# A change to a kernel

A Trainium2 kernel in raw Bass. Each change is traced through the code before it is run; then its result is given, and at the end why.

## The inputs

From the reference program:

~~~python
kernel_name = 'mk_adaln_ffn_d1_seqx_r4_cbbf86'
_drawn_inputs = setup_inputs
def setup_inputs(seed: int=0):
    np.random.seed(seed)
    _w = jnp.asarray
    def _rec_inputs():
        import jax
        import jax.numpy as jnp
        _rk = jax.random.key(seed)
        x = -7.109e-05 + 0.9999 * jax.random.normal(jax.random.fold_in(_rk, 1), (64, 64, 1024), jnp.float32)
        _lenS = 64 - jax.random.randint(jax.random.fold_in(_rk, 7), (64,), 0, max(1, 64 // 4) + 1, jnp.int32)
        _lenS2 = 64 - jax.random.randint(jax.random.fold_in(_rk, 8), (64,), 0, max(1, 64 // 4) + 1, jnp.int32)
        itok_B_0_15 = jax.random.randint(jax.random.fold_in(_rk, 11), (64,), 0, 16, jnp.int32)
        return (x, itok_B_0_15)
    x, itok_B_0_15 = _rec_inputs()
    def _L0_cond_setup():
        import jax, jax.numpy as jnp
        import numpy as np
        B, C, T = (64, 64, 1024)
        S, D = (16, 64)
        key = jax.random.key(seed)
        k1, k2, k3 = jax.random.split(key, 3)
        x = jax.random.normal(k1, (B, C, T), dtype=jnp.float32)
        condition = jax.random.randint(k2, (B,), 0, S, dtype=jnp.int64)
        bound = float(np.sqrt(6.0 / C))
        weights = jax.random.uniform(k3, (S, C, D), dtype=jnp.float32, minval=-bound, maxval=bound)
        return {'x': x, 'condition': condition, 'weights': weights}
    _L0_cond_all = _L0_cond_setup()
    _L0_cond_in = {k: v for k, v in _L0_cond_all.items() if k in ('weights',)}
    del _L0_cond_all
    def _L0_ffn_setup():
        import jax, jax.numpy as jnp
        import numpy as np
        NUM_EXPERTS = 4
        HIDDEN = 1024
        RANK = 8
        ALPHA = 8.0
        SCALE = ALPHA / RANK
        key = jax.random.key(seed)
        ks = jax.random.split(key, 6)
        B, T, H, E, R = (4, 1024, HIDDEN, NUM_EXPERTS, RANK)
        x = jax.random.normal(ks[0], (B, T, H), dtype=jnp.float32)
        W_up = jax.random.normal(ks[1], (H, H), dtype=jnp.float32) / np.sqrt(H)
        gate_w = jax.random.normal(ks[2], (E, H), dtype=jnp.float32) / np.sqrt(H)
        expert_bias = jnp.zeros((E,), dtype=jnp.float32)
        lora_A = jax.random.normal(ks[3], (E, R, H), dtype=jnp.float32) / np.sqrt(H)
        lora_B = jax.random.normal(ks[4], (E, H, R), dtype=jnp.float32) * 0.01
        return {'x': x, 'W_up': W_up, 'gate_w': gate_w, 'expert_bias': expert_bias, 'lora_A': lora_A, 'lora_B': lora_B}
    _L0_ffn_all = _L0_ffn_setup()
    _L0_ffn_in = {k: v for k, v in _L0_ffn_all.items() if k in ('W_up', 'gate_w', 'expert_bias', 'lora_A', 'lora_B')}
    del _L0_ffn_all
    return {'x': x, 'itok_B_0_15': itok_B_0_15, 'L0_cond_weights': _L0_cond_in['weights'], 'L0_ffn_W_up': _L0_ffn_in['W_up'], 'L0_ffn_gate_w': _L0_ffn_in['gate_w'], 'L0_ffn_expert_bias': _L0_ffn_in['expert_bias'], 'L0_ffn_lora_A': _L0_ffn_in['lora_A'], 'L0_ffn_lora_B': _L0_ffn_in['lora_B']}
def setup_inputs(seed=0):
    import zlib
    import numpy as np
    out = dict(_drawn_inputs(seed))
    spreads = {'L0_ffn_expert_bias': (0.0, 0.1)}
    factors = {}
    for name, (base, spread) in spreads.items():
        noise = np.random.default_rng([zlib.crc32(name.encode()), seed]).standard_normal(out[name].shape)
        drawn = base * np.exp(spread * noise) if base else spread * noise
        out[name] = jnp.asarray(drawn.astype(out[name].dtype))
    for name, factor in factors.items():
        out[name] = (out[name] * factor).astype(out[name].dtype)
    return out
~~~

## The kernel

This version passes the check below. Parts that the changes do not touch are left out, as marked.

~~~python
import concourse.bass as bass
from concourse import mybir
from contextlib import ExitStack
def adaln_ffn_kernel(
    nc: bass.Bass,
    x: bass.AP,
    cond_index: bass.AP,
    cond_weights: bass.AP,
    w_up: bass.AP,
    gate_w: bass.AP,
    expert_bias: bass.AP,
    lora_a: bass.AP,
    lora_b: bass.AP,
    out: bass.AP,
):
# ... lines 16 to 21 left out
    B, C, T = x.shape
    S, _, D = cond_weights.shape
    O, _ = w_up.shape
    E, R, _ = lora_a.shape
    P = 128
    KC = T // P
    OC = O // P
    KH = KC // 2
    OH = OC // 2
    HALF = T // 2
    ER = E * R
    GC = E + ER
    BANK = 512
    QUARTER = BANK // 2
    STRIP = 32
    BLOCKS = B // 4
    WARM_UP = 62
    ROUTE_STEPS = 7
    assert C == D and 2 * D == P and HALF == BANK and O == T and BLOCKS % 2 == 0
# ... lines 41 to 44 left out
    WIDE = BANK + GC
    ctx = ExitStack()
    with ctx:
        def sb(name, shape, dt):
            return ctx.enter_context(nc.sbuf_tensor(name, shape, dt))
        def banks(name, n):
            return ctx.enter_context(nc.psum_tensor(name, [P, n, BANK], fp32))
        def sem(name):
            return ctx.enter_context(nc.semaphore(name))
# ... lines 54 to 57 left out
        w_raw = raw.enter_context(nc.sbuf_tensor("w_raw", [P, OH, T], fp32))
        raw.close()
        for op in ("s1", "s4", "s3", "a22", "a11", "a12", "s2"):
            hl[op] = sb("hl_" + op, [P, 2, KH, P], fp32r)
        z_parts = sb("z_parts", [P, 4, ER], fp32)
        z_t = [sb(f"z_t{t}", [P, P], fp32r) for t in range(2)]
        ident = sb("ident", [P, P], fp32)
        zeros = sb("zeros", [P, P], fp32)
        cond_pair = sb("cond_pair", [P, 4, P], fp32)
        x_sb = sb("x_sb", [P, 4, T], fp32)
        lora_b_hl = sb("lora_b_hl", [P, O], fp32r)
        def weight(op):
            return sb("w_" + op, [P, 2, KH, WIDE if op in ROUTED else BANK], fp32r)
# ... lines 71 to 85 left out
        router_sb = early.enter_context(nc.sbuf_tensor("router_sb", [GC, T], fp32))
# ... lines 87 to 90 left out
        rebuilt_b22 = middle.enter_context(nc.sbuf_tensor("rebuilt_b22", [P, 2, 2, 2, QUARTER], fp32))
# ... lines 92 to 102 left out
        gate_diff = sb("gate_diff", [P, KH, GC], fp32)
        bias_sb = sb("bias_sb", [P, GC], fp32)
        partial = sb("partial", [P, GC], fp32)
        bank_x = banks("bank_x", 2)
        bank_y = banks("bank_y", 2)
        bank_b = banks("bank_b", 1)
        bank_c = banks("bank_c", 1)
        y_ps = banks("y_ps", 2)
# ... lines 111 to 146 left out
        quarter_sum = sem("quarter_sum")
        quarter_high = sem("quarter_high")
        quarter_low = sem("quarter_low")
        odd_high = sem("odd_high")
        odd_low = sem("odd_low")
        quarter_done = sem("quarter_done")
        quarter_out = sem("quarter_out")
        rebuilt = sem("rebuilt")
        fine_sum = sem("fine_sum")
        fine_high = sem("fine_high")
        fine_low = sem("fine_low")
        route_step = sem("route_step")
        z_turned = sem("z_turned")
        z_ready = sem("z_ready")
        delta11 = sem("delta11")
        delta12 = sem("delta12")
        delta21 = sem("delta21")
        delta22 = sem("delta22")
        c11_out = sem("c11_out")
        c12_out = sem("c12_out")
        c21_out = sem("c21_out")
        c12_left = sem("c12_left")
        c22_out = sem("c22_out")
        block = ctx.enter_context(nc.Block())
        PAIRS = BLOCKS // 2 - 1
        LAST = BLOCKS - 1
        def in_pairs(eng, even, odd):
            even(2, 0)
            odd(3, 0, False)
            with eng.Fori(0, PAIRS - 2) as group:
                even(group * 2 + 4, group + 1)
                odd(group * 2 + 5, group + 1, False)
# ... lines 179 to 185 stand in the diff
        def quarters(g, n):
            return 7 * g + QUARTER_AT[n]
        def wide(ap):
            return ap.rearrange("q (a n) -> q a n", a=2)
        def x_part(par, t, half):
            return x_sb[:, 2 * par + t, half * BANK:(half + 1) * BANK]
        TURNED, HIGH, LOW = 1, 2, 3
        FORMED = 1
        WEIGHT_OF = {"b11": "a11", "b21": "a12", "b22": "s4", 1: "s1", 2: "s2", 3: "s3", 4: "a22"}
        BANK_OF = {("b21", 0): (bank_b, 0), ("b11", 0): (bank_y, 0), ("b12", 0): (y_ps, 1),
                   ("b22", 0): (bank_x, 0), "gate": (bank_y, 1), ("b11", 1): (y_ps, 1),
                   ("b21", 1): (bank_x, 1), ("b12", 1): (bank_y, 1), ("b22", 1): (bank_x, 0),
                   ("b11", 2): (bank_y, 1), ("b12", 2): (y_ps, 0), ("b22", 2): (bank_c, 0),
                   ("b11", 3): (y_ps, 0), ("b12", 3): (y_ps, 1), ("b22", 3): (y_ps, 1), "lora0": (bank_c, 0),
                   "lora1": (bank_b, 0), ("b21", 2): (y_ps, 1), ("b21", 3): (y_ps, 0)}
        LAST_TURNED = ("b21", 3)
        FIRST_Y = [(0, 1), (0, 0), (1, 0), (1, 1), (2, 0), (3, 0), (3, 1), (2, 1)]
        FIRST_Y_BANK = [(y_ps, 0), (y_ps, 0), (bank_x, 0), (y_ps, 0), (bank_c, 0), (bank_b, 0), (bank_c, 0), (bank_b, 0)]
        Y_AT = {name: n + 1 for n, name in enumerate(FIRST_Y)}
        def bank_of(name):
            bank, n = BANK_OF[name]
            return bank[:, n, :]
        def first_y_bank(t, h):
            bank, n = FIRST_Y_BANK[Y_AT[t, h] - 1]
            return bank[:, n, :]
        def by_k(ap):
# ... lines 212 to 220 stand in the diff
            eng.wait_ge(t_stage[k][c], HIGH)
            eng.tensor_tensor(turn_target(WEIGHT_OF[k], c, 1), by_k(t_place(k, c)),
                              turn_target(WEIGHT_OF[k], c, 0).bitcast(fp32), ALU.subtract).then_inc(t_stage[k][c], 1)
        def columns(ap, n):
            return ap[:, n * QUARTER:(n + 1) * QUARTER]
        def two(ap):
            return ap.rearrange("q (k n) -> q k n", k=2)
        QUARTER_SUM = {5: q_sum[5][:, :], 6: q_sum[6][:, :], 3: columns(a22_even, 1), 7: columns(a22_even, 0)}
        REBUILT = {(k, n): rebuilt_b22[:, k, n, :, :] for k in range(2) for n in range(2)}
        FINE_SUM = {5: REBUILT[0, 0], 7: REBUILT[0, 1], 6: REBUILT[1, 1], 4: REBUILT[1, 0]}
        def weight_quarter(part, k, n):
            return w_of["a22"][:, part, 2 * k:2 * k + 2, n * QUARTER:(n + 1) * QUARTER]
        def fine_weight(n, part):
            return weight_quarter(part, 0, 1) if n == 4 else w_q[n][:, part, :, :]
        def low_operand(eng, op, src, q):
            eng.wait_ge(high[op], q + 1)
            eng.tensor_tensor(hl[op][:, 1, :, :], by_k(src[:, :]), hl[op][:, 0, :, :].bitcast(fp32), ALU.subtract)\
               .then_inc(low[op], 1)
        def turn_target(op, c, part):
            at = c * P + (GC if op in ROUTED and c >= 2 else 0)
            return w_of[op][:, part, :, at:at + P]
        def gate_target(op, part):
            return w_of[op][:, part, :, QUARTER:QUARTER + GC]
        def lora_columns(ap, h):
            return ap.rearrange("q (p j) -> q j p", j=OC)[:, h * OH:(h + 1) * OH, :]
        def add_s1(eng, q, second=a22):
            eng.wait_ge(y_summed, 4 * q + 4)
# ... lines 248 to 259 left out
        def _(sp):
            def load_pair(q, par, t):
                for b in range(2):
                    rows = slice(b * C, (b + 1) * C)
                    index = sp.value_load(index_sb[0:1, bass.ds(4 * q + 2 * t + b, 1)], min_val=0, max_val=S - 1)
                    sp.dma_start(cond_pair[rows, 2 * par + t, b * D:(b + 1) * D],
                                 cond_weights[bass.ds(index, 1), :, :].rearrange("s c d -> (s c) d"))\
                       .then_inc(pair_loaded[2 * par + t], 16)
            def load_first_pair(q, t):
                sp.wait_ge(index_loaded, 16)
                sp.wait_ge(pair_zero, 1)
                load_pair(q, q, t)
            def load_next_pair(q, par, t):
                sp.wait_ge(y_done, 4 * q + 2 * t - 6)
                load_pair(q, par, t)
            def load_w_up(row):
                c = row % OH
                if c >= 2:
                    for b in ("b11", "b21") if row < OH else ("b12", "b22"):
                        sp.wait_ge(piece_stage[b][c - 2], TURNED)
                sp.dma_start(w_raw[:, raw_slot(row), :], w_up[row * P:(row + 1) * P, :]).then_inc(w_up_loaded[row], 16)
# ... lines 281 to 283 left out
            sp.dma_start(x_sb[:, 0, :], x_pairs[0]).then_inc(x_loaded[0], 16)
            load_first_pair(0, 0)
            load_w_up(5)
            load_w_up(2)
            load_w_up(6)
            load_first_pair(0, 1)
            sp.dma_start(x_sb[:, 1, :], x_pairs[1]).then_inc(x_loaded[1], 16)
            load_w_up(3)
            load_w_up(7)
            sp.dma_start(lora_b_sb[:, :, :, :], lora_b.rearrange("e (p j) r -> p e j r", p=P)).then_inc(lora_b_loaded, 16)
            load_first_pair(1, 0)
            sp.dma_start(x_sb[:, 2, :], x_pairs[2]).then_inc(x_loaded[2], 16)
            load_first_pair(1, 1)
            sp.dma_start(x_sb[:, 3, :], x_pairs[3]).then_inc(x_loaded[3], 16)
            def store(q, par, t, half):
                sp.dma_start(out_pairs[2 * q + t, :, half * BANK:(half + 1) * BANK], x_part(par, t, half))\
                    .then_inc(stored[t], 16)
            def store_quarter(q, par, n):
                cols = slice(BANK + n * QUARTER, BANK + (n + 1) * QUARTER)
                sp.dma_start(out_pairs[2 * q, :, cols], x_sb[:, 2 * par, cols]).then_inc(stored[0], 16)
            def store_first_tile(q, par):
                sp.wait_ge(c11_out, q + 1)
                store(q, par, 0, 0)
                sp.wait_ge(c12_out, q + 1)
                store(q, par, 0, 1)
            def store_second_tile(q, par):
                sp.wait_ge(c21_out, q + 1)
                store(q, par, 1, 0)
# ... lines 312 to 324 stand in the diff
                    store_even_rest(q, g)
                    sp.wait_ge(c11_out, q + 1)
                    store(q, 1, 0, 0)
                    sp.wait_ge(c12_left, 1)
                    sp.wait_ge(p5_out, q + 1)
                    store_quarter(q, 1, 0)
                    store_second_tile(q, 1)
# ... lines 332 to 339 stand in the diff
                    store_first_tile(q, 1)
                    store_second_tile(q, 1)
            store_first_tile(0, 0)
# ... lines 343 to 348 stand in the diff
            sp.wait_ge(stored[0], 32 * BLOCKS + 16)
            sp.wait_ge(stored[1], 32 * BLOCKS)
        @block.gpsimd
        def _(pool):
            pool.memset(ident[:, :], 0.0).then_inc(ident_zero, 1)
            pool.wait_ge(ident_zero, 1)
            pool.affine_select(out=ident[:, :], in_=ident[:, :], compare_op=ALU.not_equal, fill=1.0,
                               base=0, pattern=[[-1, P]], channel_multiplier=1).then_inc(ident_done, 1)
            pool.memset(bias_sb[:, :], 0.0).then_inc(bias_zero, 1)
            pool.memset(cond_pair[:, :, :], 0.0).then_inc(pair_zero, 1)
            for e in range(E):
                pool.memset(rank_w[:, e:e + 1], float(E - e)).then_inc(const_done, 1)
            def spread_lora():
                pool.wait_ge(lora_b_copied, 1)
                pool.tensor_copy(lora_b4[:, :, 1, :], lora_b4[:, :, 0, :])
                pool.tensor_tensor(lora_b4[:, :, 2, :].rearrange("p j (e r) -> p j e r", e=E),
                                   lora_b_sb[:, :, :, :].rearrange("p e j r -> p j e r"),
                                   lora_b4[:, :, 0, :].rearrange("p j (e r) -> p j e r", e=E), ALU.subtract)\
                    .then_inc(lora_b_copied, 1)
                pool.wait_ge(lora_b_copied, 2)
                pool.tensor_copy(lora_b4[:, :, 3, :], lora_b4[:, :, 2, :]).then_inc(lora_b_copied, 1)
            low_sum(pool, 2, 0)
            low_operand(pool, "a12", a12, 0)
            low_operand(pool, "a11", a11, 0)
            low_sum(pool, 2, 1)
            add_s1(pool, 0)
            spread_lora()
            add_s2(pool, 0)
# ... lines 377 to 407 left out
            def even(q, g):
# ... lines 409 to 414 left out
                if isinstance(g, int) and g == 0:
# ... lines 416 to 435 left out
        def _(act):
            act.dma_start(index_sb[:, :], cond_index.rearrange("(a n) -> a n", a=1)).then_inc(index_loaded, 16)
            act.dma_start(router_sb[0:E, :], gate_w).then_inc(router_loaded, 16)
            act.dma_start(router_sb[E:GC, :], lora_a.rearrange("e r t -> (e r) t")).then_inc(router_loaded, 16)
# ... lines 440 to 442 left out
            def load_x(q, par, t):
                act.wait_ge(stored[t], 32 * (q - 1))
                act.dma_start(x_sb[:, 2 * par + t, :], x_pairs[2 * q + t]).then_inc(x_loaded[2 * par + t], 16)
# ... lines 446 to 474 left out
            def round_piece(b, c):
                act.wait_ge(piece_stage[b][c], TURNED)
                act.activation(turn_target(WEIGHT_OF[b], c, 0), by_k(bank_of((b, c))), ACT.Copy)\
                   .then_inc(piece_stage[b][c], 1)
            def copy_b12(c):
                act.wait_ge(piece_stage["b12"][c], TURNED)
                act.activation(b12_sb[:, c, :], bank_of(("b12", c)), ACT.Copy).then_inc(piece_stage["b12"][c], 1)
# ... lines 482 to 484 left out
            def round_gate():
                halves = bank_of("gate")[:, 0:KC * GC].rearrange("q (h k c) -> q h k c", h=2, c=GC)
# ... lines 487 to 495 left out
            def copy_lora(h):
                act.wait_ge(lora_stage[h], TURNED)
                act.activation(lora_columns(lora_b_hl[:, :], h), bank_of(f"lora{h}").rearrange("q (j p) -> q j p", p=P),
# ... lines 499 to 508 left out
            def move_z(q, par, t, bank):
                act.wait_ge(z_turned, 2 * q + t + 1)
                if not (isinstance(q, int) and q == 0):
# ... lines 512 to 514 left out
            act.activation(z_t[0][:, :], ident[:, :], ACT.Copy)
# ... lines 516 to 579 left out
            move_first_z(y_ps[:, 1, 0:P])
# ... lines 581 to 587 left out
            def round_even_a22(q, g):
                act.wait_ge(y_summed, 4 * q + 4)
                if isinstance(g, int) and g == 0:
                    act.wait_ge(product_done["a22"], 2)
                else:
                    act.wait_ge(quarter_done, quarters(g - 1, 4))
                act.activation(hl["a22"][:, 0, :, :], by_k(a22_even[:, :]), ACT.Copy).then_inc(high["a22"], 1)
            def round_odd_a22(q, g):
                act.wait_ge(quarter_done, quarters(g, 2))
# ... lines 597 to 603 left out
            def one(q):
# ... lines 605 to 607 left out
                load_x(q + 1, 0, 1)
                round_s4(q, True)
                round_s3(q, True)
                move_z(q, 1, 0, bank_c[:, 0, :])
                round_a11(q + 1, True)
                round_a12(q + 1, True)
                move_z(q, 1, 1, chains[0][:, 1, :])
            def even(q, g):
                load_x(q + 1, 1, 0)
                round_s1(q, True)
                round_s2(q, True)
                load_x(q + 1, 1, 1)
                round_s3(q, True)
                round_s4(q, True)
                round_even_a22(q, g)
                if isinstance(g, int) and g == 0:
                    round_fine(5)
                    round_fine(7)
                move_z(q, 0, 0, bank_c[:, 0, :])
                round_a11(q + 1, True)
                if isinstance(g, int) and g == 0:
                    act.wait_ge(product_done["a22"], 2)
                    act.wait_ge(rebuilt, 4)
                    round_fine(6)
                    round_fine(4)
                round_a12(q + 1, True)
                move_z(q, 0, 1, chains[1][:, 1, :])
            def odd(q, g, closing):
# ... lines 636 to 641 stand in the diff
                round_quarter(3, g)
                round_quarter(7, g)
                round_s4(q, True)
                round_s3(q, True)
                round_odd_a22(q, g)
                move_z(q, 1, 0, y_ps[:, 1, :])
                if not closing:
                    round_a11(q + 1, True)
                    round_a12(q + 1, True)
                move_z(q, 1, 1, chains[0][:, 1, :])
            one(1)
            in_pairs(act, even, odd)
        @block.tensor
        def _(pe):
            def wait_y_inputs(q, par, t):
                pe.wait_ge(x_loaded[2 * par + t], 8 * (q - par) + 16)
                pe.wait_ge(pair_loaded[2 * par + t], 16 * (q - par) + 32)
                pe.wait_ge(y_summed, 4 * q + 2 * t)
            def make_y(q, par, t):
                for d in range(2):
                    for j in range(4):
                        for b in range(2):
                            rows = slice(b * C, (b + 1) * C)
# ... lines 665 to 671 stand in the diff
                pe.wait_ge(x_loaded[t], 16)
# ... lines 673 to 691 stand in the diff
                pe.wait_ge(lora_b_copied, 3)
                for j in range(OH):
                    mm = pe.transpose(bank_of(f"lora{h}")[:, j * P:(j + 1) * P],
                                      lora_b4[:, h * OH + j, :, :].rearrange("p n q -> p (n q)"), ident[:, :])
                mm.then_inc(lora_stage[h], 1)
            def wait_piece_read(b, c):
                if b == "b11":
                    pe.wait_ge(t_stage[3][c], LOW)
                elif b == "b21":
                    pe.wait_ge(t_stage[4][c], LOW)
                elif b == "b22":
                    pe.wait_ge(piece_stage[b][c], LOW)
                    pe.wait_ge(t_stage[2][c], FORMED)
                else:
                    pe.wait_ge(piece_stage[b][c], HIGH)
            def wait_y_moved(t, h):
                pe.wait_ge(y_summed, Y_AT[t, h])
            def wait_pieces(b, half):
                for c in (2 * half, 2 * half + 1):
                    pe.wait_ge(piece_stage[b][c], LOW)
            def wait_sums(k, half):
                for c in (2 * half, 2 * half + 1):
                    pe.wait_ge(t_stage[k][c], LOW)
            def multiply_half(op, n, bank, fresh):
                pe.wait_ge(low[op], 1)
                cols = slice(QUARTER + GC, WIDE) if n else slice(0, QUARTER + GC)
                dst = bank[:, n, 0:QUARTER] if n else bank[:, 0, 0:QUARTER + GC]
                for k in range(KH):
                    for a, b in ((0, 0), (0, 1), (1, 0)):
                        mm = pe.matmul(dst, hl[op][:, a, k, :], w_of[op][:, b, k, cols],
                                       start=(fresh and k == 0 and a + b == 0),
                                       stop=(k == KH - 1 and a == 1), skip_group_check=not fresh)
                if n:
                    mm.then_inc(product_done[op], 1)
            def multiply(op, q, bank, fresh, ahead_of_last=None):
                pe.wait_ge(low[op], q + 1)
                w = w_of[op]
                if op in ROUTED:
                    pieces = [(bank[:, 0, 0:QUARTER + GC], slice(0, QUARTER + GC)),
                              (bank[:, 1, 0:QUARTER], slice(QUARTER + GC, WIDE))]
# ... lines 732 to 736 left out
                for k in range(KH):
                    for a, b in ((0, 0), (0, 1), (1, 0)):
                        if ahead_of_last and k == KH - 1 and a == 1:
                            ahead_of_last()
                        for dst, cols in pieces:
                            mm = pe.matmul(dst, hl[op][:, a, k, :], w[:, b, k, cols],
                                           start=(fresh and k == 0 and a + b == 0),
                                           stop=(k == KH - 1 and a == 1), skip_group_check=not fresh)
                mm.then_inc(product_done[op], 1)
            def add_delta(t, dst, src):
                return pe.matmul(dst, z_t[t][:, :], src, start=False, stop=True, skip_group_check=True)
            def add_delta_pair(t, bank):
                for n in range(2):
                    mm = add_delta(t, bank[:, n, 0:QUARTER], lora_b_hl[:, n * QUARTER:(n + 1) * QUARTER])
                return mm
            def turn_z(dst, q, t):
                pe.wait_ge(route_step, ROUTE_STEPS * (2 * q + t + 1))
                pe.transpose(dst, z_parts[:, :, :].rearrange("p n q -> p (n q)"), ident[:, :]).then_inc(z_turned, 1)
# ... lines 755 to 757 left out
            def delta12_of(q):
                add_delta(0, bank_c[:, 0, :], lora_b_hl[:, BANK:O]).then_inc(delta12, 1)
# ... lines 760 to 762 left out
            def second_delta(q, chain):
# ... lines 764 to 766 left out
                add_delta(1, bank_b[:, 0, :], lora_b_hl[:, BANK:O]).then_inc(delta22, 1)
            def first_delta22():
                pe.wait_ge(p5_out, 1)
                add_delta(1, bank_b[:, 0, :], lora_b_hl[:, BANK:O]).then_inc(delta22, 1)
# ... lines 771 to 775 left out
            def third_product(q, pair):
                pe.wait_ge(low["s4"], q + 1)
                for k in range(KH):
                    if k == KH - 1:
                        turn_second_z(q, pair)
                    for a, b in ((0, 0), (0, 1), (1, 0)):
                        mm = pe.matmul(bank_c[:, 0, :], hl["s4"][:, a, k, :], w_of["s4"][:, b, k, 0:BANK],
                                       start=(k == 0 and a + b == 0), stop=(k == KH - 1 and a == 1))
                mm.then_inc(product_done["s4"], 1)
# ... lines 785 to 864 left out
            turn_z(y_ps[:, 1, 0:P], 0, 0)
# ... lines 866 to 868 left out
            multiply("s4", 0, bank_c, True)
# ... lines 870 to 874 left out
            multiply("s1", 0, bank_b, True)
# ... lines 876 to 883 left out
            def one(q):
# ... lines 885 to 890 left out
                multiply("a22", q, bank_c, True)
# ... lines 892 to 895 left out
                turn_z(bank_c[:, 0, 0:P], q, 0)
                pe.wait_ge(c22_out, q)
                multiply("s1", q, bank_b, True)
# ... lines 899 to 905 left out
            def even(q, g):
# ... lines 907 to 915 left out
                turn_z(bank_c[:, 0, 0:P], q, 0)
                pe.wait_ge(c22_out, q)
                multiply("s1", q, bank_b, True)
# ... lines 919 to 925 left out
            def quarter(bank, fresh, left, right):
                for k in range(2):
                    for a, b in ((0, 0), (0, 1), (1, 0)):
                        mm = pe.matmul(bank[:, 0, 0:QUARTER], left[:, a, k, :], right[:, b, k, :],
                                       start=(fresh and k == 0 and a + b == 0), stop=(k == 1 and a == 1),
                                       skip_group_check=not fresh)
                mm.then_inc(quarter_done, 1)
            def q1(g):
                quarter(bank_c, True, hl["a22"][:, :, 0:2, :], w_of["a22"][:, :, 0:2, 0:QUARTER])
            def q2(g):
                pe.wait_ge(low["a22"], g + 3)
                quarter(bank_b, True, hl["a22"][:, :, 2:4, :], w_of["a22"][:, :, 2:4, 0:QUARTER])
            def q3(g):
                pe.wait_ge(quarter_low, sums(g, 3))
                quarter(bank_b, False, hl_q[3], w_of["a22"][:, :, 2:4, QUARTER:BANK])
            def q4(g):
                pe.wait_ge(odd_low, g + 1)
                quarter(bank_c, False, hl["a22"][:, :, 2:4, :], w_of["a22"][:, :, 0:2, QUARTER:BANK])
            def q_of_sum(n, g, bank, fresh):
                pe.wait_ge(quarter_low, sums(g, n))
                quarter(bank, fresh, hl_q[n], w_q[n])
            def first_quarters(q, g, chain, pair):
                pe.wait_ge(c11_out, q)
                multiply("a11", q, chain, True)
                pe.wait_ge(c22_out, q)
                q2(g)
                pe.wait_ge(c21_out, q)
                multiply("a12", q, pair, True)
                pe.wait_ge(c12_out, q)
                q1(g)
                pe.wait_ge(quarter_out, quarters(g, 2))
                if isinstance(g, int) and g == 0:
                    pe.wait_ge(fine_low, 4)
# ... lines 959 to 968 stand in the diff
                if closing:
                    close(q, g, chain, pair)
                    return
                pe.wait_ge(quarter_out, quarters(g, 3))
                multiply("s1", q, bank_b, True)
                pe.wait_ge(y_summed, 4 * q + 4)
                turn_z(y_ps[:, 1, 0:P], q, 0)
                pe.wait_ge(quarter_out, quarters(g, 6))
                q_of_sum(7, g, bank_c, False)
                wait_y_inputs(q + 1, 0, 0)
                delta11_of(q, pair)
                make_y(q + 1, 0, 0)
                pe.wait_ge(u2_out, q + 1)
                multiply("s3", q, chain, False)
                pe.wait_ge(quarter_out, quarters(g, 7))
                wait_y_inputs(q + 1, 0, 1)
                q4(g)
                make_y(q + 1, 0, 1)
                pe.wait_ge(quarter_out, quarters(g, 4))
                third_product(q, pair)
                pe.wait_ge(u3_out, q + 1)
                second_delta(q, chain)
            def last_columns(n):
                dst, cols = y_ps[:, n, 0:QUARTER], slice(n * QUARTER, (n + 1) * QUARTER)
                for k in range(KH):
                    for a, b in ((0, 0), (0, 1), (1, 0)):
                        mm = pe.matmul(dst, hl["s4"][:, a, k, :], w_of["s4"][:, b, k, cols],
                                       start=(k == 0 and a + b == 0), stop=False, skip_group_check=True)
                pe.wait_ge(z_ready, 2 * LAST + 1)
                add_delta(0, dst, lora_b_hl[:, BANK + n * QUARTER:BANK + (n + 1) * QUARTER]).then_inc(delta12, 1)
            def close(q, g, chain, pair):
                pe.wait_ge(y_summed, 4 * q + 4)
                turn_z(y_ps[:, 1, 0:P], q, 0)
# ... lines 1002 to 1006 left out
                pe.wait_ge(quarter_out, quarters(g, 6))
                q_of_sum(7, g, bank_c, False)
                pe.wait_ge(quarter_out, quarters(g, 3))
                multiply("s1", q, bank_b, True)
                turn_second_z(q, pair)
                pe.wait_ge(quarter_out, quarters(g, 7))
# ... lines 1013 to 1019 left out
        def _(dve):
            def low_piece(b, c):
                dve.wait_ge(piece_stage[b][c], HIGH)
                dve.tensor_tensor(turn_target(WEIGHT_OF[b], c, 1), by_k(bank_of((b, c))),
                                  turn_target(WEIGHT_OF[b], c, 0).bitcast(fp32), ALU.subtract)\
                   .then_inc(piece_stage[b][c], 1)
            def form_sum(k, c):
                if k == 1:
                    dve.wait_ge(piece_stage["b12"][c], HIGH)
                    dve.wait_ge(piece_stage["b11"][c], HIGH)
                    a, b = b12_sb[:, c, :], bank_of(("b11", c))
                elif k == 2:
                    dve.wait_ge(t_stage[1][c], FORMED)
                    dve.wait_ge(piece_stage["b22"][c], HIGH)
                    a, b = bank_of(("b22", c)), t_place(1, c)
                elif k == 3:
                    dve.wait_ge(t_stage[2][c], FORMED)
                    dve.wait_ge(piece_stage["b11"][c], LOW)
                    a, b = t_place(2, c), bank_of(("b11", c))
                else:
                    dve.wait_ge(t_stage[2][c], FORMED)
                    dve.wait_ge(piece_stage["b21"][c], LOW)
                    a, b = bank_of(("b21", c)), t_place(2, c)
                dve.tensor_tensor(t_place(k, c), a, b, ALU.subtract).then_inc(t_stage[k][c], 1)
            def low_gate():
                halves = bank_of("gate")[:, 0:KC * GC].rearrange("q (h k c) -> q h k c", h=2, c=GC)
                dve.wait_ge(gate_stage, HIGH)
                for to, half in (("a11", 0), ("a12", 1), ("s2", 1)):
                    dve.tensor_tensor(gate_target(to, 1), halves[:, half], gate_target(to, 0).bitcast(fp32),
# ... lines 1049 to 1055 left out
            def scores_of(bank):
                return bank[:, 0, QUARTER:QUARTER + GC]
            def z_sel_of(bank):
                return bank[:, 0, QUARTER + GC:QUARTER + GC + ER]
# ... lines 1060 to 1072 left out
            def select_z(n, bank):
                dve.wait_ge(route_step, ROUTE_STEPS * n + 4)
                dve.scalar_tensor_tensor(
                    out=z_sel_of(bank).rearrange("p (e r) -> p e r", e=E),
                    in0=ranks[:, :].unsqueeze(2).to_broadcast([P, E, R]), scalar=first[:, 0:1],
                    in1=scores_of(bank)[:, E:GC].rearrange("p (e r) -> p e r", e=E),
# ... lines 1079 to 1099 left out
            def add_pair(bank, par, t, half):
                return dve.tensor_tensor(wide(x_part(par, t, half)), bank[:, :, 0:QUARTER], wide(x_part(par, t, half)),
                                         ALU.add)
            def add_bank(bank, par, t, half):
                return dve.tensor_tensor(x_part(par, t, half), bank[:, 0, :], x_part(par, t, half), ALU.add)
            def after_p1(q, par):
                dve.wait_ge(product_done["a11"], q + 1)
                dve.tensor_tensor(partial[:, :], chains[par][:, 0, QUARTER:QUARTER + GC], bias_sb[:, :], ALU.add)
# ... lines 1108 to 1115 left out
            def after_p4(q, par):
                dve.wait_ge(product_done["a22"], q + 1)
                add_bank(bank_c, par, 1, 0).then_inc(p4_out, 1)
# ... lines 1119 to 1121 left out
            def after_p5(q, par):
                dve.wait_ge(product_done["s1"], q + 1)
                dve.wait_ge(u2_out, q + 1)
                add_bank(bank_b, par, 0, 1).then_inc(p5_out, 1)
# ... lines 1126 to 1132 left out
            def after_delta12(q, par):
                dve.wait_ge(delta12, q + 1)
                dve.wait_ge(p5_out, q + 1)
                add_bank(bank_c, par, 0, 1).then_inc(c12_out, 1)
            def after_delta21(q, par):
                dve.wait_ge(delta21, q + 1)
                add_pair(chains[par], par, 1, 0).then_inc(c21_out, 1)
            def after_delta22(q, par):
                dve.wait_ge(delta22, q + 1)
                dve.wait_ge(u3_out, q + 1)
                add_bank(bank_b, par, 1, 1).then_inc(c22_out, 1)
# ... lines 1144 to 1179 left out
            low_sum(dve, 3, 2)
            low_piece("b21", 3)
            form_sum(4, 2)
            after_p6(0, 0)
            low_gate_difference()
            form_sum(4, 3)
            low_sum(dve, 4, 2)
            score_p2(0, 0)
            route(0, 0, 0, False)
            low_sum(dve, 1, 3)
            low_operand(dve, "a11", a11, 1)
            low_sum(dve, 4, 3)
            low_sum(dve, 1, 1)
            after_p7(0, 0)
            after_delta11(0, 0)
            route(0, 0, 1)
            after_p5(0, 0)
            after_delta12(0, 0)
            after_delta22(0, 0)
            after_delta21(0, 0)
            low_operand(dve, "a12", a12, 1)
            low_operand(dve, "a22", a22, 1)
            def turn_y(q, t, h, to):
                if to is a12:
                    dve.wait_ge(low["s4"], q)
                elif to is a21:
                    dve.wait_ge(low["s3"], q)
                dve.wait_ge(y_done, 4 * q + 2 * t + 2)
# ... lines 1208 to 1214 stand in the diff
                                  weight_quarter(1, k, n).bitcast(fp32), ALU.add).then_inc(rebuilt, 1)
            def low_fine(n):
                dve.wait_ge(fine_high, FINE_AT[n])
                dve.tensor_tensor(fine_weight(n, 1), FINE_SUM[n], fine_weight(n, 0).bitcast(fp32), ALU.subtract)\
                   .then_inc(fine_low, 1)
            def one(q):
                after_p1(q, 1)
                low_operand(dve, "s1", s1_sum, q)
                low_operand(dve, "s2", s2_sum, q)
                after_p2(q, 1)
                after_p4(q, 1)
                low_operand(dve, "s4", a12, q)
                low_operand(dve, "s3", a21, q)
                after_p6(q, 1)
                turn_y(q + 1, 0, 0, a11)
                turn_y(q + 1, 0, 1, a12)
                dve.wait_ge(lora_stage[1], HIGH)
                dve.wait_ge(t_stage[1][0], LOW)
                dve.wait_ge(t_stage[1][2], LOW)
                rebuild(0, 0)
                rebuild(0, 1)
                after_p5(q, 1)
                low_operand(dve, "a11", a11, q + 1)
                after_delta11(q, 1)
                rebuild(1, 0)
                rebuild(1, 1)
                low_operand(dve, "a12", a12, q + 1)
# ... lines 1242 to 1245 left out
                after_delta12(q, 1)
                dve.wait_ge(p4_out, q)
                after_delta21(q, 1)
                after_delta22(q, 1)
# ... lines 1250 to 1252 left out
                                  ALU.subtract).then_inc(low["a22"], 1)
            def low_odd_a22(g):
                dve.wait_ge(odd_high, g + 1)
                dve.tensor_tensor(hl["a22"][:, 1, 2:4, :], two(columns(a22, 1)), hl["a22"][:, 0, 2:4, :].bitcast(fp32),
                                  ALU.subtract).then_inc(odd_low, 1)
            def low_quarter(n, g):
                dve.wait_ge(quarter_high, sums(g, n))
                dve.tensor_tensor(hl_q[n][:, 1, :, :], two(QUARTER_SUM[n]), hl_q[n][:, 0, :, :].bitcast(fp32),
                                  ALU.subtract).then_inc(quarter_low, 1)
            def even(q, g):
                after_p1(q, 0)
                low_operand(dve, "s2", s2_sum, q)
                low_operand(dve, "s1", s1_sum, q)
                after_p2(q, 0)
                low_operand(dve, "s3", a21, q)
                low_operand(dve, "s4", a12, q)
                after_p6(q, 0)
                turn_y(q + 1, 0, 0, a11)
                turn_y(q + 1, 0, 1, a12)
                after_p5(q, 0)
                low_operand(dve, "a11", a11, q + 1)
                after_delta11(q, 0)
                if isinstance(g, int) and g == 0:
                    low_fine(5)
                    low_fine(7)
                low_even_a22(g)
                low_operand(dve, "a12", a12, q + 1)
                after_p7(q, 0)
# ... lines 1281 to 1292 stand in the diff
                    dve.wait_ge(quarter_out, quarters(g, after))
                cols = columns(x_sb[:, tile, :], half)
                dve.tensor_tensor(cols, bank[:, 0, 0:QUARTER], cols, ALU.add).then_inc(quarter_out, 1)
            def odd(q, g, closing):
                low_quarter(5, g)
                after_p1(q, 1)
                dve.wait_ge(c21_out, q)
                drain(2, g, bank_b, 1, 0, 0)
                low_operand(dve, "s2", s2_sum, q)
                if not closing:
                    low_operand(dve, "s1", s1_sum, q)
                score_p2(q, 1)
                drain(1, g, bank_c, 1, 0, 2)
                low_quarter(6, g)
                drain(5, g, bank_b, 3, 1, 0)
                low_quarter(3, g)
                if closing:
# ... lines 1310 to 1317 stand in the diff
                    low_odd_a22(g)
                    after_delta11(q, 1)
                    add_columns(q, 0).then_inc(c12_left, 1)
                    after_p7(q, 1)
                    route(q, 1, 1)
                    drain(7, g, bank_c, 3, 1, 5)
                    dve.wait_ge(c12_left, 1)
                    after_p5(q, 1)
                    drain(4, g, bank_c, 3, 0, 0)
                    dve.wait_ge(quarter_out, quarters(g, 4))
                    after_delta21(q, 1)
# ... lines 1329 to 1336 stand in the diff
                low_operand(dve, "s4", a12, q)
                low_operand(dve, "s3", a21, q)
                after_p5(q, 1)
                drain(7, g, bank_c, 3, 1, 5)
                low_odd_a22(g)
                after_delta11(q, 1)
                turn_y(q + 1, 0, 0, a11)
                turn_y(q + 1, 0, 1, a12)
                low_operand(dve, "a11", a11, q + 1)
                after_p7(q, 1)
                drain(4, g, bank_c, 3, 0, 0)
                route(q, 1, 1)
                low_operand(dve, "a12", a12, q + 1)
                turn_y(q + 1, 1, 0, a21)
                turn_y(q + 1, 1, 1, a22_even)
                after_delta12(q, 1)
                dve.wait_ge(quarter_out, quarters(g, 4))
                after_delta21(q, 1)
                after_delta22(q, 1)
            def add_columns(q, n):
                dve.wait_ge(delta12, LAST + n + 1)
                dve.wait_ge(u2_out, q + 1)
                if n:
                    dve.wait_ge(p5_out, q + 1)
                cols = x_sb[:, 2, BANK + n * QUARTER:BANK + (n + 1) * QUARTER]
                return dve.tensor_tensor(cols, y_ps[:, n, 0:QUARTER], cols, ALU.add)
            one(1)
            in_pairs(dve, even, odd)
# ... lines 1365 to 1381 left out
~~~

## The check

Each version is built for the chip and then run in the instruction-level simulator with its race detector on. The run must end, and the outputs must be finite and agree with the reference within bounds. A version can fail by a data race, a semaphore race, a deadlock, NaN or inf, wrong values, a read of memory that it has not written, or a refusal by the build. The simulator fills memory that was never written with NaN and refuses most reads of bytes that still belong to an earlier tile.

## Change 1, to the kernel above

~~~diff
--- before.py
+++ after.py
@@ -179,7 +179,7 @@
             even(LAST - 1, PAIRS - 1)
             odd(LAST, PAIRS - 1, True)
         SUM_AT = {5: 1, 6: 2, 3: 3, 7: 4}
-        QUARTER_AT = {2: 1, 1: 2, 5: 3, 6: 4, 3: 5, 7: 6, 4: 7}
+        QUARTER_AT = {2: 1, 1: 2, 5: 3, 3: 4, 6: 5, 7: 6, 4: 7}
         FINE_AT = {5: 1, 7: 2, 6: 3, 4: 4}
         def sums(g, n):
             return 4 * g + SUM_AT[n]
@@ -212,9 +212,8 @@
             return ap.rearrange("q (k n) -> q k n", n=P)
         def t_place(k, c):
             return {1: t_sb[:, c, :], 2: b12_sb[:, c, :], 3: bank_of(("b11", c)), 4: bank_of(("b21", c))}[k]
-        def tokens(row, half, k):
-            span = row[:, half * HALF:(half + 1) * HALF]
-            return span.rearrange("q (n k) -> q k n", k=KH)[:, k, :]
+        def strips(ap, j):
+            return ap.rearrange("q (c j n) -> q j c n", j=4, n=STRIP)[:, j, :, :]
         def raw_slot(row):
             return row // OH * 2 + row % 2
         def low_sum(eng, k, c):
@@ -312,13 +311,14 @@
                 sp.wait_ge(c22_out, q + 1)
                 store(q, par, 1, 1)
             def even(q, g):
-                load_next_pair(q + 1, 1, 0)
-                load_next_pair(q + 1, 1, 1)
+                if not (isinstance(q, int) and q == LAST - 1):
+                    load_next_pair(q + 2, 0, 0)
+                    load_next_pair(q + 2, 0, 1)
                 store_first_tile(q, 0)
                 sp.wait_ge(c22_out, q + 1)
                 store(q, 0, 1, 1)
             def store_even_rest(q, g):
-                sp.wait_ge(quarter_out, quarters(g, 3))
+                sp.wait_ge(quarter_out, quarters(g, 6))
                 sp.dma_start(out_pairs[2 * q - 1, :, 0:BANK], x_part(0, 1, 0)).then_inc(stored[1], 16)
             def odd(q, g, closing):
                 if closing:
@@ -332,8 +332,8 @@
                     sp.wait_ge(c12_out, q + 1)
                     store_quarter(q, 1, 1)
                 else:
-                    load_next_pair(q + 1, 0, 0)
-                    load_next_pair(q + 1, 0, 1)
+                    load_next_pair(q + 2, 1, 0)
+                    load_next_pair(q + 2, 1, 1)
                     store_even_rest(q, g)
                     sp.wait_ge(stored[1], 32 * q)
                     sp.dma_start(x_sb[:, 1, :], x_pairs[2 * q + 3]).then_inc(x_loaded[1], 16)
@@ -343,6 +343,8 @@
             store_second_tile(0, 0)
             load_next_pair(2, 0, 0)
             load_next_pair(2, 0, 1)
+            load_next_pair(3, 1, 0)
+            load_next_pair(3, 1, 1)
             store_first_tile(1, 1)
             store_second_tile(1, 1)
             in_pairs(sp, even, odd)
@@ -636,6 +638,8 @@
                 if not closing:
                     load_x(q + 1, 0, 0)
                 round_s1(q, True)
+                if isinstance(g, int) and g == 0:
+                    act.wait_ge(fine_low, 4)
                 round_quarter(5, g)
                 round_s2(q, True)
                 round_quarter(6, g)
@@ -665,7 +669,7 @@
                             at = b * D + d * STRIP
                             mm = pe.matmul(y_ps[j * STRIP:(j + 1) * STRIP, b, d * QUARTER:(d + 1) * QUARTER],
                                            cond_pair[rows, 2 * par + t, at:at + STRIP],
-                                           wide(x_sb[rows, 2 * par + t, :])[:, :, j * P:(j + 1) * P],
+                                           strips(x_sb[rows, 2 * par + t, :], j),
                                            start=True, stop=True, tile_position=(b * C, j * STRIP))
                 mm.then_inc(y_done, 2)
             def make_first_y(t, h):
@@ -673,19 +677,20 @@
                 pe.wait_ge(pair_loaded[t], 32)
                 for k in range(KH):
                     mm = pe.matmul(first_y_bank(t, h)[:, k * P:(k + 1) * P],
-                                   tokens(x_sb[:, t, :], h, k), cond_pair[:, t, :], start=True, stop=True)
+                                   x_sb[:, t, (h * KH + k) * P:(h * KH + k + 1) * P], cond_pair[:, t, :],
+                                   start=True, stop=True)
                 mm.then_inc(y_done, 1)
             def turn(b, c):
                 row, half = {"b11": (c, 0), "b21": (c, 1), "b12": (OH + c, 0), "b22": (OH + c, 1)}[b]
                 pe.wait_ge(w_up_loaded[row], 16)
                 for k in range(KH):
                     mm = pe.transpose(bank_of((b, c))[:, k * P:(k + 1) * P],
-                                      tokens(w_raw[:, raw_slot(row), :], half, k), ident[:, :])
+                                      w_raw[:, raw_slot(row), half * HALF + k * P:half * HALF + (k + 1) * P], ident[:, :])
                 mm.then_inc(piece_stage[b][c], 1)
             def turn_gate():
                 pe.wait_ge(router_loaded, 32)
                 for k in range(KC):
-                    mm = pe.transpose(bank_of("gate")[:, k * GC:(k + 1) * GC], tokens(router_sb[:, :], k // KH, k % KH),
+                    mm = pe.transpose(bank_of("gate")[:, k * GC:(k + 1) * GC], router_sb[:, k * P:(k + 1) * P],
                                       ident[0:GC, 0:GC])
                 mm.then_inc(gate_stage, 1)
             def turn_lora(h):
@@ -959,10 +964,10 @@
                 q_of_sum(5, g, bank_b, True)
                 pe.wait_ge(p1_out, q + 1)
                 multiply("s2", q, chain, False)
+                pe.wait_ge(quarter_out, quarters(g, 5))
+                q3(g)
                 pe.wait_ge(quarter_out, quarters(g, 1))
                 q_of_sum(6, g, bank_c, False)
-                pe.wait_ge(quarter_out, quarters(g, 5))
-                q3(g)
             def odd(q, g, closing):
                 chain, pair = chains[1], chains[0]
                 first_quarters(q, g, chain, pair)
@@ -1208,7 +1213,7 @@
                 for b in range(2):
                     turned = dve.transpose(
                         to[:, :].rearrange("p (k b d n) -> p b d k n", k=KH, b=2, d=2)[:, b, :, :, :],
-                        y_ps[:, b, :].rearrange("p (d h n k) -> p h d k n", d=2, h=2, k=KH)[:, h, :, :, :])
+                        y_ps[:, b, :].rearrange("p (d h k n) -> p h d k n", d=2, h=2, k=KH)[:, h, :, :, :])
                 turned.then_inc(y_summed, 1)
             def rebuild(k, n):
                 dve.tensor_tensor(REBUILT[k, n], weight_quarter(0, k, n).bitcast(fp32),
@@ -1281,12 +1286,12 @@
                 route(q, 0, 1)
                 turn_y(q + 1, 1, 0, a21)
                 turn_y(q + 1, 1, 1, a22)
+                after_delta12(q, 0)
+                after_delta21(q, 0)
+                after_delta22(q, 0)
                 if isinstance(g, int) and g == 0:
                     low_fine(6)
                     low_fine(4)
-                after_delta12(q, 0)
-                after_delta21(q, 0)
-                after_delta22(q, 0)
             def drain(n, g, bank, tile, half, after):
                 dve.wait_ge(quarter_done, quarters(g, n))
                 if after:
@@ -1310,8 +1315,8 @@
                     route(q, 1, 0)
                     low_operand(dve, "s4", a12, q)
                     after_p6(q, 1)
-                    drain(6, g, bank_c, 1, 1, 0)
-                    drain(3, g, bank_b, 1, 1, 6)
+                    drain(3, g, bank_b, 1, 1, 0)
+                    drain(6, g, bank_c, 1, 1, 3)
                     low_operand(dve, "s3", a21, q)
                     low_quarter(7, g)
                     low_operand(dve, "s1", s1_sum, q)
@@ -1329,8 +1334,8 @@
                     after_delta22(q, 1)
                     add_columns(q, 1).then_inc(c12_out, 1)
                     return
-                drain(6, g, bank_c, 1, 1, 0)
-                drain(3, g, bank_b, 1, 1, 6)
+                drain(3, g, bank_b, 1, 1, 0)
+                drain(6, g, bank_c, 1, 1, 3)
                 route(q, 1, 0)
                 after_p6(q, 1)
                 low_quarter(7, g)
~~~

### Trace

1. Hunks in order.
   - `QUARTER_AT` swaps 3 and 6 (3 is now 4, 6 is now 5).
   - `tokens` goes and `strips` comes.
   - SP `even` and `odd` load condition pairs two blocks ahead into `cond_pair`. `store_even_rest` waits on 6 instead of 3. Pair 3 is preloaded before the stores of block 1.
   - ACT `odd` gains `act.wait_ge(fine_low, 4)` at g == 0.
   - `make_y`, `make_first_y`, `turn` and `turn_gate` take contiguous 128-column slices or strips.
   - PE issues q3 before q6.
   - `turn_y` reads `(d h k n)`.
   - DVE `even` moves `low_fine(6)` and `low_fine(4)` behind the three delta adds. `odd` drains 3 before 6 in both branches.

2. Does the quarter numbering match the issue order? PE runs q2, q1, q5, s2, q3, q6, q7, q4, so `quarter_done` in a group goes 1 to 7 in exactly that order. DVE drains 2, 1, 5, 3, 6, 7, 4, so `quarter_out` follows the same table. With g = 0: `drain(3)` waits for done 4, `drain(6)` for done 5, and `drain(7)` with after=5 for out 3. The group total stays 7, so middle and last groups only shift by 7g.

3. Bank b: q5 starts it, and `drain(5)` reads it. `pe.wait_ge(quarter_out, quarters(g, 5))` (out 3) stands before q3, which accumulates there. `drain(3)` reads, and `pe.wait_ge(quarter_out, quarters(g, 3))` is now out 4, exactly drain 3, before `multiply("s1", q, bank_b, True)`. Bank c: q1, drain 1 (out 2), q6, drain 6 (out 5), then q7 behind `quarters(g, 6)` = 5. No engine pair meets in a bank. The accumulated values are kept, since nothing printed writes either bank between its quarters.

4. Drains 3 and 6 both add into tile 1, half 1. The second now carries `after` 3, meaning out ≥ 4, so the same-engine read after write has its semaphore; the Trainium skill says the DVE drain alone would not make this safe. `store_even_rest` reads tile 1 columns 0:512, touched by drains 2, 1, 3, 6. It waits for `quarters(g, 6)` = 5, the last of them.

5. Can q3 ahead of q6 lock up? q3 needs `quarter_low` sums(g, 3) = 3. DVE does `low_quarter(6)`, `drain(5)`, `low_quarter(3)`, all before either drain. `drain(5)` needs q5, already issued. ACT rounds 5, 6, 3, 7. The body of `round_quarter` is left out; if rounding 3 waited for q6, this would lock, but no printed line says so. In the closing branch, `after_p6` and `route` precede the drains; `after_p6` depends on s2 and `route` on a12, both issued before q3. No printed cycle.

6. Contraction order. Previously token index = half*512 + 4n + k; now it is half*512 + 128k + n, with n on the partition. `make_first_y` uses `(h * KH + k) * P`, `turn` uses `half * HALF + k * P`, and `turn_gate` uses `k * P` over k = 0..7. Stationary, weight and gate/LoRA rows therefore agree. Output columns come from `w_up` rows and are not permuted.

7. `make_y`: 1024 = 8*4*32, so `strips` gives [64, 8, 32], 256 columns as before. Column c*32 + n of strip j holds token c*128 + j*32 + n. With c = 4h + k this is 512h + 128k + (32j + n). `turn_y` splits 512 as d=2, h=2, k=4, n=32, so column d*256 + h*128 + k*32 + n. The 32×32 block transpose puts n on partition 32j + n, matching step 6. For j=3, h=1, k=2, n=5 the token is 512+256+101, and the partition is 101. Both views keep [p, d, k, n]. The operands are an SBUF fp32 moving input and a PSUM DVE source, with no new memory.

8. Pair prefetch counts. B=64, so BLOCKS=16, PAIRS=7, LAST=15. Pairs 2 and 3 are preloaded. even(2) loads 4 and odd(3) loads 5. The loop runs q=4..13 and loads 6..15. even(14) loads none, and odd(15) is closing. Every pair is loaded once, and the highest index is 63.

9. Reuse of `cond_pair`: pair q+2 waits for y_done 4(q+2)+2t-6 = 4q+2t+2, the count after `make_y(q, par, t)`. even(2): 10 and 12. odd(3): 14 and 16. even(12): 50 and 52. Correct, because later `make_y` calls go t=0 then t=1. `pair_loaded` thresholds stay 16(q-par)+32. A later load cannot feed an earlier wait, since its own y_done gate follows that wait.

10. Does the early load of pair 3 break this? `load_next_pair(3, 1, 0)` waits for 6, but `FIRST_Y` puts (2, 1) eighth, so count 6 leaves tile 2 half-read. The other protection is `store_second_tile(0, 0)` just before, with `sp.wait_ge(c22_out, q + 1)` = 1. That needs `delta22` from PE in `bank_b`. (2, 1) also uses `bank_b`; placed between `multiply("s1", 0, bank_b, True)` and delta22 it would wreck the product.
    So it comes before s1 or after delta22 of block 0. Matmuls complete in program order, so in the first case the load is ordered transitively. The PE lines 785 to 864 are left out. The printed DVE tail from `low_sum(dve, 3, 2)` has no first-y move after the deltas, and `low_operand(dve, "a12", a12, 1)` directly follows them, which favours the early place.

11. Can the new SP waits deadlock? even(q) needs `make_y(q, 0, 1)`, issued in odd(q-1) before `second_delta`, whose c22 SP already awaited. Odd(q) needs `make_y(q, 1, t)`; its x loads depend on stores of q-2, already issued. For pair 3, y_done 6 and 8 come from the first y's, which need pairs loaded earlier on the same queue. Nothing waits backwards.

12. `low_fine` moved later: ACT at odd(3, 0) waits for `fine_low` 4. DVE reaches it after `after_delta22(2, 0)`, which needs PE's even part and ACT's even part (`move_z(q, 0, 1, ...)`, already issued). ACT's `load_x(4, 0, 0)` and `round_s1(3)` need stores of block 2 and y's turned before the deltas. `rebuilt_b22` belongs to the `middle` stack, so a later buffer may share its bytes; the new ACT wait stands before the first `round_quarter`. Where Pool forms its quarter sums is left out; `turn_y` of a22 already preceded `low_fine(6)` before, so that overlap was possible earlier too. PE keeps `pe.wait_ge(fine_low, 4)` before q5.

13. Weighing: the permutation is consistent, and the quarter order, drains and waits moved together. The riskiest access is the early write of `cond_pair` slot 2 for pair 3. Its own count is too small, and `sp.wait_ge(c22_out, q + 1)` in `store_second_tile(0, 0)` closes it, given the bank_b argument. If that failed, it would be a data race. The forecast is a pass.

Verdict before the run: it passes the check (chance of passing: 80 in 100).

### Result

The version passed the check. It also gave the right result on a Trainium2 chip.

## Why change 1 passed

A near version failed with a data race:

~~~text
RaceCondition: Single-core race (core 0)
WRITE(hl_q3) without proper synchronization with prior op READ(rebuilt_b22) which is DVE instruction #155, but this WRITE is only synchronized with DVE instructions through #151.
Prior Instruction I-3661 : DVE TensorTensor wait:S[fine_high]>=4 out=[dt.float32r@w_a22_set+2304:[[4096, 128], [512, 2], [1, 256]]] in=[dt.float32@rebuilt_b22_set+1024:[[2048, 128], [1, 512]], dt.float32@w_a22_set+256:[[4096, 128], [512, 2], [1, 256]]] op=AluOpType.subtract  update:S[fine_low]++1
[cut]
~~~

From that version to this one:

~~~diff
--- before.py
+++ after.py
@@ -639,4 +639,6 @@
                     load_x(q + 1, 0, 0)
                 round_s1(q, True)
+                if isinstance(g, int) and g == 0:
+                    act.wait_ge(fine_low, 4)
                 round_quarter(5, g)
                 round_s2(q, True)
~~~

The easiest break is the move of `low_fine(6)` and `low_fine(4)` in DVE `even`. They now follow `after_delta12`, `after_delta21` and `after_delta22`, yet they still read `rebuilt_b22`.

The near version lacked only the new lines in ACT `odd`: at g == 0, `act.wait_ge(fine_low, 4)` ahead of `round_quarter(5, g)`. Its message names WRITE(hl_q3) against READ(rebuilt_b22) by I-3661, DVE #155. That read waits for fine_high>=4 and starts at element 1024, which is `REBUILT[1, 0]`, the source of `low_fine(4)`. So the message itself shows that the two names overlap; the allocation of `hl_q` is left out. The writer is likely `round_quarter(3, g)` on ACT, whose body is also left out.

The write was ordered only through DVE #151. That is likely `after_delta12(2, 0)`, reached through `c12_out`, the store, and the wait for 96 on `stored[0]` in `load_x(4, 0, 0)`. `low_fine(4)` comes four DVE instructions later.

With the wait, all four `fine_low` increments precede every rounding of a quarter sum. PE's own `pe.wait_ge(fine_low, 4)` orders PE, not ACT's write. The rule, an ordered wait between a read and another engine's reuse of its bytes, comes from the message.

The trace in hindsight. The forecast was right. Step 12 decided it: it saw that a later buffer may share the bytes of `rebuilt_b22` and that "the new ACT wait stands before the first `round_quarter`". That is the line the near version lacked. Step 13 ranked the early `cond_pair` write as riskiest instead; the near run shows the hazard that step 12 closed.



Step 10 rests on the left-out PE lines for where the first y's are issued, step 5 on the unseen body of `round_quarter`, step 11 on the unseen `make_y` calls in PE `one` and `even`, and step 12 on the unseen layout. The pass settles these doubts for this program: no race on `cond_pair` slot 2 was found, q3 ahead of q6 did not lock up, and the contiguous token order gave right values.

To carry over. When reads of a scratch buffer are moved later on one engine, check which buffer reuses those bytes and whether the engine that writes it waits for the last moved read; a wait on a third engine does not order that write unless the writer in turn waits for something that engine issues after its wait.
